# A change to a kernel

A Trainium2 kernel in raw Bass for eight cores. Each change is traced through the code before it is run; then its result is given, and at the end why.

## The inputs

From the reference program:

~~~python
kernel_name = 'mk_flamingo_gated_d1_seqx_r4_c58f4e'
~~~

The reference program's inputs, by name, type and shape, before any split over the cores:

~~~text
x: float32 [4, 1024, 256]
ctx_1024: float32 [4, 77, 256]
mask_BxS2_ff1: float32 [4, 77]
g_xattn: float32 [1]
g_ffn: float32 [1]
L0_xattn_wq: float32 [256, 256]
L0_xattn_wk: float32 [256, 256]
L0_xattn_wv: float32 [256, 256]
L0_xattn_ln_gamma: float32 [256]
L0_xattn_ln_beta: float32 [256]
L0_xattn_dense_w: float32 [256, 256]
L0_xattn_dense_b: float32 [256]
L0_ffn_wqkv: float32 [2, 256, 1536]
L0_ffn_q_scale: float32 [2, 64]
L0_ffn_k_scale: float32 [2, 64]
L0_ffn_wo: float32 [2, 512, 256]
L0_ffn_ln_g: float32 [2, 256]
L0_ffn_ln_b: float32 [2, 256]
L0_ffn_w1: float32 [2, 256, 1364]
L0_ffn_b1: float32 [2, 1364]
L0_ffn_w2: float32 [2, 682, 256]
L0_ffn_b2: float32 [2, 256]
~~~

## The kernel

This version passes the check below. Parts that the changes do not touch are left out, as marked.

~~~python
from contextlib import ExitStack
import numpy as np
import concourse.bass as bass
from concourse import mybir
from concourse.alu_op_type import AluOpType as ALU
ACT = mybir.ActivationFunctionType
AX = mybir.AxisListType
F32 = mybir.dt.float32
BF16 = mybir.dt.bfloat16
F32R = mybir.dt.float32r
P = 128
D = 256
DC = D // P
NB, S = 4, 1024
CTX = 77
LAYERS = 2
EPS5, EPS6 = 1e-5, 1e-6
XH, XD = 16, 16
XHC = P // XD
KVC = P + XHC
ROWS_OF_HEAD = S * XD // D
QT = S // P
H, HD = 8, 64
INNER = H * HD
HP = H // 2
HID = 682
MC = 114
NM = -(-HID // MC)
MW = [MC] * (NM - 1) + [HID - MC * (NM - 1)]
AW = DC * 3 * INNER + HP * D
MASKED = -1e30
NCORES = 8
T = 6
OWN = T - 1
FIRST_OUT = OWN * P
SECOND_AT = S - T * P
XHN = T * P // ROWS_OF_HEAD
# ... lines 38 to 44 left out
def position_tables(first_token):
    half = np.arange(0, HD, 2, dtype=np.float32)
    inv = (np.float32(1.0) / np.float32(10000.0) ** (half / np.float32(HD))).astype(np.float32)
# ... lines 48 to 50 left out
    base = ((half + np.float32(0.4 * HD)) / np.float32(1.4 * HD)).astype(np.float32)
    power = ((t - S // 2) / np.float32(64.0)).astype(np.float32)
    scale = (base[None, :] ** power[:, None]).astype(np.float32)
    scale = np.concatenate([scale, scale], -1)
    cos, sin = np.cos(freqs), np.sin(freqs)
    sign = np.concatenate([np.ones(HD // 2), -np.ones(HD // 2)]).astype(np.float32)
    t4 = np.stack([np.stack([cos * scale, sin * scale * sign], 1),
                   np.stack([cos / scale, sin / scale * sign], 1)], 1).astype(np.float32)
    return np.ascontiguousarray(t4.reshape(T, P, 2, 2, HD).transpose(1, 0, 2, 3, 4))
def masks(second):
    q, k = np.arange(P)[:, None], np.arange(P)[None, :]
    m = np.zeros((P, 2, 2, P), np.float32)
    m[:, :, 0] = np.where(k < q, MASKED, 0.0)[:, None]
    m[:, :, 1] = np.where(k > q, MASKED, 0.0)[:, None]
    if not second:
        m[:, 0, 0] = MASKED
# ... lines 67 to 74 left out
ROW_W = ROW["qk_scale"] + LAYERS * 2 * HD
COL = {"q_gamma": 0, "q_beta": DC, "mask": 2 * DC, "halo": 2 * DC + 1, "ln": 2 * DC + 2}
COL["b1"] = COL["ln"] + LAYERS * 2 * DC
COL_W = COL["b1"] + LAYERS * 2 * NM
def program(nc, ctx_in, x_seq, x_own, xw_in, dw, rows_in, cols_in, kv_rows_in, wqkv, wo, w1, w2,
            tables_in, masks_in, blocks_in, ident_in, out):
    ctx = ExitStack()
    with ctx:
        place = {"": -(-nc.sbuf_base // 64) * 64}
        def sb(name, shape, dt=F32, over=None, skip=0):
            words = int(np.prod(shape[1:])) * (2 if dt == BF16 else 4) // 4
            place[name] = place[over] + 4 * skip if over else place[""]
            if not over:
                place[""] += -(-words * 4 // 32) * 32
            return nc.alloc_sbuf_tensor_at(name, shape, dt, offset=place[name])
        def sem(name):
            return ctx.enter_context(nc.semaphore(name))
        def sems(names):
            return [sem(n) for n in names.split()]
# ... lines 94 to 100 stand in the diff
        attn_hi_sb = sb("attn_hi_sb", [P, AW], F32R)
        attn_lo_sb = sb("attn_lo_sb", [P, AW], F32R)
        attn_w = sb("attn_w", [P, AW], over="attn_lo_sb")
        w1_hi, w1_lo = (sb(n, [P, DC * 2 * HID], F32R) for n in ("w1_hi", "w1_lo"))
        w1_flat = sb("w1_flat", [P, DC * 2 * HID], over="w1_lo")
        w2_s = [sb(n, [MC, NM, D], F32R) for n in ("w2_hi", "w2_lo")]
        w2_in = sb("w2_in", [MC, NM, D], over="w2_lo")
        def attn_views(w):
            return (w[:, 0:DC * 3 * INNER].rearrange("p (c n) -> p c n", c=DC),
                    w[:, DC * 3 * INNER:AW].rearrange("p (c n) -> p c n", c=HP))
        def w1_view(w):
            return w[:, :].rearrange("p (c n) -> p c n", c=DC)
        wqkv_in, wo_in = attn_views(attn_w)
        wqkv_s, wo_s = zip(attn_views(attn_hi_sb), attn_views(attn_lo_sb))
        w1_in, w1_s = w1_view(w1_flat), (w1_view(w1_hi), w1_view(w1_lo))
        tab = sb("tab", [P, LAYERS, T, 2, 2, HD])
        mask_sb = sb("mask_sb", [P, 2, 2, P], BF16)
        XW = T * P + 2
        xT = sb("xT", [P, 2, DC, XW], F32R)
        probs = sb("probs", [P, 2, 4, 2 * P])
        pT = sb("pT", [P, 2, 4, 2, P])
        kH = sb("kH", [P, HP, T, P], F32R)
        spare = sb("spare", [P, HP * T * P])
        kL = sb("kL", [P, HP, T, P], F32R)
        values = sb("values", [P, T, INNER])
        sq = sb("sq", [P, 2, INNER])
        ssum = sb("ssum", [P, 2 * H])
        rn = sb("rn", [P, 2, 2 * H])
# ... lines 129 to 136 stand in the diff
        oraw = sb("oraw", [P, HP, P], over="spare", skip=INNER)
        onorm = sb("onorm", [P, HP, P])
        oT = sb("oT", [P, 2, HP, P], F32R)
        NMAX = GMAX * P
        shifted = sb("shifted", [P, T, P])
        fst = sb("fst", [P, GMAX, 2, 6])
        fmv = sb("fmv", [P, GMAX, 2])
        fve = sb("fve", [P, GMAX])
        frs = sb("frs", [P, GMAX])
        hn = sb("hn", [P, GMAX, D])
        hnT = sb("hnT", [P, DC, NMAX], over="rot")
        hnTh = sb("hnTh", [P, DC, NMAX], F32R, over="rot", skip=DC * NMAX)
        hnTl = sb("hnTl", [P, DC, NMAX], F32R, over="sq")
        hid = sb("hid", [P, NM, NMAX], over="values", skip=INNER)
        hidl = sb("hidl", [P, NM, NMAX], F32R, over="hid")
        hidh = sb("hidh", [P, NM, NMAX], F32R, over="probs")
        gel = sb("gel", [P, 2, NMAX], over="probs", skip=NM * NMAX)
        minus_half = sb("minus_half", [P, 8])
        ones = sb("ones", [P, P])
        ps = [ctx.enter_context(nc.psum_tensor(f"ps{i}", [P, 512], F32)) for i in range(8)]
# ... lines 157 to 168 left out
        xn = sb("xn", [P, XG, D], over="probs")
        xnT = sb("xnT", [P, 2, 2, DC, 2 * P], over="probs", skip=XG * D)
# ... lines 171 to 186 left out
        d_ctx, d_xw, d_rows, d_cols, d_own, d_dense, d_blocks, d_small, d_attn_w, d_output_w, d_tab, d_ffn_w, d_out = sems(
            "d_ctx d_xw d_rows d_cols d_own d_dense d_blocks d_small d_attn_w d_output_w d_tab d_ffn_w d_out")
        d_xq = sems("d_xq0 d_xq1")
        d_shifted = [sem(f"d_shifted{t}") for t in range(T)]
        consts_set, vp_ones, column_zeroed, tanh_done, folded, tab_ready = sems(
            "consts_set vp_ones column_zeroed tanh_done folded tab_ready")
        attn_hi, attn_lo, attn_lo_pool, w1_rounded, w1_split, w2_rounded, w2_split = sems(
            "attn_hi attn_lo attn_lo_pool w1_rounded w1_split w2_rounded w2_split")
        ctxT_ps, ctxT_ready, ctx_projected, ctx_stats, ctx_moments, ctx_var, ctx_rstd, ctx_normed, ctx_features = sems(
            "ctxT_ps ctxT_ready ctx_projected ctx_stats ctx_moments ctx_var ctx_rstd ctx_normed ctx_features")
        key_values_ps, key_values_ready = sems("key_values_ps key_values_ready")
        st_done, mv_done, ve_done, rs_done, std_inverted, normed = (
            {t: sem(f"{t}_{w}") for t in NORM_TILES}
            for w in ("stats", "moments", "var", "rstd", "std_inverted", "normed"))
        beta_added, xT_ps, xT_ready, queries_ps, xqT_ps, relu_ready, qprime_ready, attended = sems(
            "beta_added xT_ps xT_ready queries_ps xqT_ps relu_ready qprime_ready attended")
        z_sums_ready, z_ready, att_ready, attT_ps, attT_ready, dense_done, y_centred, x1_ready, x_ready = sems(
            "z_sums_ready z_ready att_ready attT_ps attT_ready dense_done y_centred x1_ready x_ready")
        halo_normed, ones_set, x1_gated = sems("halo_normed ones_set x1_gated")
        hT_ps, hT_ready, hTlo_ready, v_proj, k_proj, q_proj, v_ready = sems(
            "hT_ps hT_ready hTlo_ready v_proj k_proj q_proj v_ready")
        k_squared, k_summed, k_clipped, k_inverted = sems("k_squared k_summed k_clipped k_inverted")
# ... lines 209 to 216 stand in the diff
            "ffn_stats ffn_moments ffn_var ffn_rstd hn_ready hnT_ps hnT_ready hnT_hi hnT_lo0 hnT_lo1")
        expanded, gelu_ready, hid_ready, hid_hi, hid_lo, contracted, b2_added, summed_out = sems(
            "expanded gelu_ready hid_ready hid_hi hid_lo contracted b2_added summed_out")
        block = ctx.enter_context(nc.Block())
        HALF_SPLIT = ((0, 0), (0, 1), (1, 0))
        def f32(ap):
            return ap.bitcast(F32)
        def attn_parts():
            return [tuple(w[:, :, i * INNER:(i + 1) * INNER] for w in (wqkv_in, *wqkv_s)) for i in range(3)]\
                + [(wo_in, *wo_s)]
        def kv_before(l, t):
            return t if l == 0 else T + t - 1
        def q_before(l, t):
            return l * OWN + t - 1
        def first_tile(l):
            return 0 if l == 0 else 1
        def row(name, width, at=0, parts=P):
# ... lines 234 to 249 left out
            return ps[(2, 6)[k] + i]
        def xqT_bank(k, i):
            return ps[(0, 2)[k] + i]
        def y_bank(t):
            return ps[(0, 1, 2, 3, 7, 4)[t]][:, 0:D]
        def group_width(g):
            return len(GROUPS[g]) * P
        def hnT_bank(g, c):
            return ps[6][:, c * group_width(g):(c + 1) * group_width(g)] if g == 0 else ps[5 - c][:, 0:group_width(g)]
        def hidden_bank(g, m, part):
            if g == 0:
                return ps[(5, 4, 0, 1, 2, 3)[m]][:, part * group_width(g):(part + 1) * group_width(g)]
            return ps[2 * (m % 2) + part][:, 0:group_width(g)]
        def output_bank(t):
# ... lines 264 to 269 stand in the diff
            sp.dma_start(xq[:, 0:XG, :], x_view[:, 0:XG, :]).then_inc(d_xq[0], 16)
            sp.dma_start(ident[:, :], ident_in).then_inc(d_ctx, 16)
            sp.dma_start(ctx_sb[:, :], ctx_in).then_inc(d_ctx, 16)
            sp.dma_start(xw[:, :, :], xw_in).then_inc(d_xw, 16)
            sp.dma_start(xq[:, XG:QT, :], x_view[:, XG:QT, :]).then_inc(d_xq[1], 16)
            sp.dma_start(cols[:, :], cols_in).then_inc(d_cols, 16)
            sp.dma_start(kv_rows[:, :, :], kv_rows_in.partition_broadcast(CTX)).then_inc(d_rows, 16)
            sp.dma_start(rows[:, :], rows_in.partition_broadcast(P)).then_inc(d_rows, 16)
            sp.dma_start(blocks[:, :, :], blocks_in).then_inc(d_blocks, 16)
            sp.dma_start(dw_sb[:, :, :], dw.rearrange("(c p) n -> p c n", p=P)).then_inc(d_dense, 16)
            sp.dma_start(state[:, :, :], x_own.rearrange("(w p) d -> p w d", p=P)).then_inc(d_own, 16)
            def load_qkv_weights(l):
                sp.dma_start(wqkv_in, wqkv[l].rearrange("(c p) n -> p c n", p=P)).then_inc(d_attn_w, 16)
            def load_output_weights(l):
# ... lines 284 to 289 left out
            def load_shifted(l, t):
                half = slice(P, D)
# ... lines 292 to 299 left out
            sp.dma_start(tab[:, 0, :, :, :, :], tables_in).then_inc(d_tab, 16)
# ... lines 301 to 303 left out
                    load_shifted(l, t)
                    if t == T - 3 and l + 1 < LAYERS:
                        sp.wait_ge(q_proj, q_before(l, T - 1) + 1)
                        load_qkv_weights(l + 1)
                if l + 1 < LAYERS:
                    load_output_weights(l + 1)
                    sp.wait_ge(x_ready, T + OWN * (l + 1))
                    load_ffn_weights(l + 1)
            out_view = out.rearrange("(w p) d -> p w d", p=P)
            for t in range(1, T):
                sp.wait_ge(summed_out, t)
                sp.dma_start(out_view[:, t - 1, :], x1[:, t, :]).then_inc(d_out, 16)
            sp.wait_ge(d_out, 16 * OWN)
# ... lines 317 to 323 stand in the diff
            pool.wait_ge(consts_set, 1)
            def inverse_std(t, k, done):
                pool.wait_ge(ve_done[t], k + 1)
                pool.tensor_tensor(rs_of[t, k][:, :], ve_of[t, k][:, :], minus_half[:, 0:NORM_TILES[t][0]], ALU.pow)\
                    .then_inc(done, 1)
            def rstd_and_shift(t, k):
                inverse_std(t, k, std_inverted[t])
                pool.wait_ge(std_inverted[t], k + 1)
                pool.tensor_tensor(nm_of[t, k][:, :], nm_of[t, k][:, :], rs_of[t, k][:, :], ALU.mult)\
                    .then_inc(rs_done[t], 1)
            rstd_and_shift("lnx", 0)
            rstd_and_shift("lnx", 1)
            rstd_and_shift("lnq", 0)
# ... lines 337 to 341 left out
            for t in range(T):
                pool.tensor_tensor(state[:, t, :], state[:, t, :], bT[:, :], ALU.add).then_inc(beta_added, 1)
# ... lines 344 to 354 left out
            def invert_norms(t, n, half, clipped, inverted):
                c = slice(half * H, half * H + H)
                pool.wait_ge(clipped, n + 1)
                pool.tensor_tensor(rn[:, t % 2, c], ssum[:, c], minus_half[:, 0:H], ALU.pow).then_inc(inverted, 1)
            def invert_k(l, t):
                invert_norms(t, kv_before(l, t), 0, k_clipped, k_inverted)
            def invert_q(l, t):
                invert_norms(t, q_before(l, t), 1, q_clipped, q_inverted)
            def rotate_keys(l, t):
# ... lines 364 to 366 left out
                src = khat[:, :].rearrange("p (h d) -> p h d", h=H)
                pool.tensor_tensor(rot[:, 1, 0, :].rearrange("p (h d) -> p h d", h=H), src,
                                   tab[:, l, t:t + 1, 1, 0, :].to_broadcast((P, H, HD)), ALU.mult)
                dst = rot[:, 1, 1, :].rearrange("p (h a e) -> p h a e", h=H, a=2)
                src = khat[:, :].rearrange("p (h a e) -> p h a e", h=H, a=2)
                for a in range(2):
                    ins = pool.tensor_tensor(
                        dst[:, :, 1 - a, :], src[:, :, a, :],
                        tab[:, l, t:t + 1, 1, 1, a * 32:a * 32 + 32].to_broadcast((P, H, 32)), ALU.mult)
                ins.then_inc(k_prod, 1)
            def split_w1(l, piece, pieces):
                width = DC * 2 * HID // pieces
                part = slice(piece * width, (piece + 1) * width)
                pool.wait_ge(d_ffn_w, (l + 1) * 16 * 3)
                pool.tensor_tensor(w1_hi[:, part], w1_flat[:, part], ones[:, 0:1].to_broadcast((P, width)), ALU.mult)\
                    .then_inc(w1_rounded, 1)
                pool.wait_ge(w1_rounded, l * pieces + piece + 1)
                pool.tensor_tensor(w1_lo[:, part], w1_flat[:, part], f32(w1_hi[:, part]), ALU.subtract)\
                    .then_inc(w1_split, 1)
            def split_w2(l):
                parts = ((slice(0, MC), slice(0, NM - 1)), (slice(0, MW[-1]), slice(NM - 1, NM)))
                for r, m in parts:
                    width = (m.stop - m.start) * D
                    pool.tensor_tensor(w2_s[0][r, m, :].rearrange("p m n -> p (m n)"),
                                       w2_in[r, m, :].rearrange("p m n -> p (m n)"),
                                       ones[r, 0:1].to_broadcast((r.stop, width)), ALU.mult).then_inc(w2_rounded, 1)
# ... lines 393 to 404 left out
            def add_b2(l, g):
                for t in GROUPS[g]:
# ... lines 407 to 409 left out
                    pool.tensor_tensor(state[:, t, :], state[:, t, :], row("b2", D, l * D), ALU.add).then_inc(b2_added, 1)
# ... lines 411 to 450 left out
        def _(act):
            act.wait_ge(ctxT_ps, 1)
            act.activation(ctxT[:, :, 0:CTX], ps[5][:, 0:D].rearrange("p (c t) -> p c t", c=DC)[:, :, 0:CTX],
                           ACT.Copy).then_inc(ctxT_ready, 1)
            def normalise(t, k, src, dst):
                for j in range(NORM_TILES[t][0]):
                    act.wait_ge(rs_done[t], k + 1)
                    act.activation(dst(j), src(j), ACT.Identity, bias=nm_of[t, k][:, j:j + 1],
                                   scale=rs_of[t, k][:, j:j + 1]).then_inc(normed[t], 1)
            def x_in(k):
                normalise("lnx", k, lambda j: xq[:, XG * k + j, :], lambda j: xn[:, j, :])
                for i in range(2):
                    act.wait_ge(xT_ps, 2 * k + i + 1)
                    act.activation(xnT[:, k, i, :, :], xT_bank(k, i)[:, :].rearrange("p (c t) -> p c t", c=DC), ACT.Copy)\
# ... lines 465 to 467 left out
            def q_out(k):
                for i in range(2):
                    act.wait_ge(xqT_ps, 2 * k + i + 1)
                    act.wait_ge(d_cols, 16)
                    a0 = (2 * k + i) * 2 * P // XD
                    for c in range(DC):
                        act.activation(reluT[:, c, :, :, a0:a0 + 2 * P // XD],
                                       xqT_bank(k, i)[:, c * D:(c + 1) * D].rearrange("p (a i m) -> p m i a", i=2, m=QT),
                                       ACT.Relu, bias=col("q_beta", c), scale=col("q_gamma", c)).then_inc(relu_ready, 1)
            def round_attn(l):
                act.wait_ge(d_attn_w, (l + 1) * 16)
                for loaded, hi, _ in attn_parts()[0:3]:
                    act.activation(hi, loaded, ACT.Copy).then_inc(attn_hi, 1)
            def round_output(l):
                act.wait_ge(d_output_w, (l + 1) * 16)
                for loaded, hi, _ in attn_parts()[3:4]:
# ... lines 484 to 489 stand in the diff
                q_in(k)
                q_out(k)
            round_attn(0)
            round_output(0)
            for n in range(XHN // 4):
                act.wait_ge(attT_ps, n + 1)
                act.activation(attT[:, :, 4 * n:4 * n + 4, :],
                               ps[4 + n][:, :].rearrange("p (h i a) -> p i h a", h=4, i=2), ACT.Copy).then_inc(attT_ready, 1)
            def inner_input(k):
                for j in range(YG):
                    t = k * YG + j
                    act.wait_ge(rs_done["lnf"], k + 1)
                    ins = act.activation(state[:, t, :], x1[:, t, :], ACT.Identity, bias=nm_of["lnf", k][:, j:j + 1],
                                         scale=rs_of["lnf", k][:, j:j + 1])
                    if t == 0:
                        ins.then_inc(halo_normed, 1)
                        act.wait_ge(halo_normed, 1)
                        ins = act.activation(state[:, t, :], state[:, t, :], ACT.Copy, scale=col("halo"))
                    ins.then_inc(x_ready, 1)
            def copy_hT(l, t):
                act.wait_ge(hT_ps, kv_before(l, t) + 1)
                act.activation(xT[:, 0, :, 1 + t * P:1 + (t + 1) * P], ps[6][:, 0:D].rearrange("p (c t) -> p c t", c=DC),
                               ACT.Copy).then_inc(hT_ready, 1)
# ... lines 513 to 518 left out
                n = q_before(l, t)
                act.wait_ge(q_summed, n)
                act.wait_ge(q_prod, n + 1)
                act.activation(sq[:, 1, :], ps[4][:, :], ACT.Square).then_inc(q_squared, 1)
            def copy_v(l, t):
                act.wait_ge(v_proj, kv_before(l, t) + 1)
                act.activation(values[:, value_slot(l, t), :], v_bank(t)[:, :], ACT.Copy).then_inc(v_ready, 1)
            def round_q(l, t):
                act.wait_ge(qT_ps, q_before(l, t) + 1)
                act.activation(qS[:, 0, :, :], ps[4][:, :].rearrange("p (h t) -> p h t", h=HP), ACT.Copy).then_inc(q_hi, 1)
            def round_k(l, t):
                act.wait_ge(kT_ps, kv_before(l, t) + 1)
                act.activation(kH[:, :, t, :], kT_bank(t)[:, :].rearrange("p (h t) -> p h t", h=HP), ACT.Copy)\
                   .then_inc(k_hi, 1)
# ... lines 533 to 544 stand in the diff
                act.wait_ge(pv_done, 2 * n)
                for i in range(2):
                    ins = act.activation(pT[:, a, 2 * i:2 * i + 2, :, :],
                                         ps[2 * a + i][:, :].rearrange("p (h b q) -> p h b q", h=2, b=2), ACT.Copy)
                ins.then_inc((pTA_ready, pTB_ready)[a], 1)
            def copy_o(l, t):
                n = q_before(l, t)
                act.wait_ge(pv_done, 2 * n + 2)
                act.wait_ge(on_ready, n)
                act.activation(oraw[:, :, :], ps[7][:, :].rearrange("p (h t) -> p h t", h=HP), ACT.Copy).then_inc(o_copied, 1)
            def step(l, t):
                if t > 1:
                    copy_o(l, t - 1)
                exps(l, t, 0)
# ... lines 559 to 569 left out
            def copy_hnT(l, g):
                act.wait_ge(expanded, (l * NG + g) * 2 * NM)
                for c in range(DC):
                    act.wait_ge(hnT_ps, (l * NG + g) * DC + (DC if g == 0 else c + 1))
                    act.activation(hnT[:, c, 0:group_width(g)], hnT_bank(g, c), ACT.Identity,
                                   bias=col("ln", l * 2 * DC + DC + c), scale=col("ln", l * 2 * DC + c)).then_inc(hnT_ready, 1)
            def gelu(l, g, m):
                act.wait_ge(expanded, (l * NG + g) * 2 * NM + 2 * m + (2 if g == 0 else 1))
                act.wait_ge(hid_ready, (l * NG + g) * NM + (m - 1 if m else 0))
                act.activation(gel[0:MW[m], m % 2, 0:group_width(g)], hidden_bank(g, m, 0)[0:MW[m]], ACT.Gelu,
                               bias=col("b1", l * 2 * NM + NM + m, parts=MW[m])).then_inc(gelu_ready, 1)
# ... lines 581 to 587 left out
            for l in range(LAYERS):
# ... lines 589 to 612 left out
                act.wait_ge(pv_done, 2 * q_before(l, T - 1) + 1)
# ... lines 614 to 630 left out
        def _(pe):
            pe.wait_ge(d_ctx, 32)
            for c in range(DC):
                mm = pe.transpose(ps[5][:, c * P:c * P + CTX], ctx_sb[:, c * P:(c + 1) * P], ident[0:CTX, 0:CTX])
# ... lines 635 to 647 left out
            def transposes_x(k):
                for i in range(2):
                    for jj in range(2):
                        pe.wait_ge(normed["lnx"], XG * k + 2 * i + jj + 1)
                        for c in range(DC):
                            mm = pe.transpose(xT_bank(k, i)[:, c * D + jj * P:c * D + (jj + 1) * P],
                                              xn[:, 2 * i + jj, c * P:(c + 1) * P], ident[:, :])
# ... lines 655 to 664 left out
            def transposes_q(k):
                for i in range(2):
                    for jj in range(2):
                        pe.wait_ge(normed["lnq"], XG * k + 2 * i + jj + 1)
                        for c in range(DC):
                            mm = pe.transpose(xqT_bank(k, i)[:, c * D + jj * P:c * D + (jj + 1) * P],
                                              qn[:, 2 * i + jj, c * P:(c + 1) * P], ident[:, :])
# ... lines 672 to 682 left out
            def transposes_att():
                pe.wait_ge(att_ready, QT)
                for h in range(XHN):
                    mm = pe.transpose(ps[4 + h // 4][:, h % 4 * P:(h % 4 + 1) * P],
                                      att[:, h, :, :].rearrange("p m e -> p (m e)"), ident[:, :])
                    if h % 4 == 3:
                        mm.then_inc(attT_ps, 1)
            def dense():
                heads = P // ROWS_OF_HEAD
                for t in range(T):
# ... lines 693 to 695 left out
                    for c in range(DC):
                        mm = pe.matmul(y_bank(t),
                                       attT[:, c, t * heads:(t + 1) * heads, :].rearrange("p h a -> p (h a)"),
                                       dw_sb[:, c, :], start=(c == 0), stop=False)
                    pe.wait_ge(ones_set, 1)
                    mm = pe.matmul(y_bank(t), ones[0:1, :], row("dense_b", D, parts=1), start=False, stop=True)
                    mm.then_inc(dense_done, 1)
            transposes_x(0)
            queries(0)
            transposes_x(1)
            project_context()
            queries(1)
            transposes_q(0)
            transposes_q(1)
            key_values()
            pe.wait_ge(key_values_ready, 1)
            attend(0)
# ... lines 713 to 719 stand in the diff
                    pe.wait_ge(after, count)
                for c in range(DC):
                    mm = pe.transpose(ps[6][:, c * P:(c + 1) * P], state[:, t, c * P:(c + 1) * P], ident[:, :])
                mm.then_inc(hT_ps, 1)
            def project(l, t, i, bank, done):
                pe.wait_ge(hTlo_ready, kv_before(l, t) + 1)
                for c in range(DC):
                    at = t * P + 1 - c
                    for n, (a, b) in enumerate(HALF_SPLIT):
                        mm = pe.matmul(bank[:, :], xT[:, a, c, at:at + P], wqkv_s[b][:, c, i * INNER:(i + 1) * INNER],
                                       start=(c == n == 0), stop=(c == DC - 1 and n == 2))
                mm.then_inc(done, 1)
            def project_q(l, t):
# ... lines 733 to 737 left out
            def transpose_rotated(l, i, bank, done):
                for hp in range(HP):
                    for a in range(2):
                        mm = pe.matmul(bank[:, hp * P:(hp + 1) * P], rot[:, i, a, hp * P:(hp + 1) * P],
                                       ident[:, :], start=(a == 0), stop=(a == 1), is_transpose=True)
                mm.then_inc(done, 1)
            def transpose_q(l, t):
                pe.wait_ge(q_prod, q_before(l, t) + 1)
                pe.wait_ge(q_squared, q_before(l, t) + 1)
                transpose_rotated(l, 0, ps[4], qT_ps)
            def transpose_k(l, t):
                pe.wait_ge(k_prod, kv_before(l, t) + 1)
                transpose_rotated(l, 1, kT_bank(t), kT_ps)
# ... lines 751 to 759 stand in the diff
                    pe.wait_ge(k_hi, kv_before(l, t) + 1)
                    pe.wait_ge(k_lo, kv_before(l, t) + 1)
                for j in range(2):
# ... lines 763 to 778 stand in the diff
                pe.wait_ge((pTA_ready, pTB_ready)[a], n + 1)
                pe.wait_ge(o_copied, n)
                if a == 0:
                    pe.wait_ge(v_ready, kv_before(l, t) + 1)
                for j in range(2):
                    hp = 2 * a + j
                    for b in range(2):
                        for half in range(2):
                            h = 2 * hp + half
                            mm = pe.matmul(ps[7][half * HD:(half + 1) * HD, hp * P:(hp + 1) * P],
                                           values[:, value_slot(l, t - 1 + b), h * HD:(h + 1) * HD],
                                           pT[:, a, 2 * half + j, b, :], start=(b == 0), stop=(b == 1))
                mm.then_inc(pv_done, 1)
            def spread_linv(l, t):
                pe.wait_ge(linv_wide_ready, q_before(l, t) + 1)
                for hp in range(HP):
                    mm = pe.transpose(linv_bank(t)[:, hp * P:(hp + 1) * P],
                                      linv_wide[:, hp * P:(hp + 1) * P], ident[:, :])
# ... lines 797 to 832 left out
            def transpose_hn(l, g):
                if g:
                    pe.wait_ge(hid_ready, (l * NG + g - 1) * NM + 2)
                for c in range(DC):
                    for j, t in enumerate(GROUPS[g]):
                        pe.wait_ge(hn_ready, q_before(l, t) + 1)
                        mm = pe.transpose(hnT_bank(g, c)[:, j * P:(j + 1) * P], hn[:, j, c * P:(c + 1) * P], ident[:, :])
                    mm.then_inc(hnT_ps, 1)
            def expand(l, g, m):
# ... lines 842 to 844 left out
                for part, off in ((0, HID), (1, 0)):
                    bank = hidden_bank(g, m, part)
                    for c in range(DC):
                        pe.wait_ge((hnT_lo0, hnT_lo1)[c], base + 1)
                        w = slice(off + m * MC, off + m * MC + MW[m])
# ... lines 850 to 935 left out
        def _(dve):
            dve.memset(ones[:, :], 1.0).then_inc(ones_set, 1)
            dve.memset(vp[:, :, P:KVC], 1.0).then_inc(vp_ones, 1)
            def stats(t, k, src, eps):
# ... lines 940 to 946 left out
                dve.tensor_scalar(nm_of[t, k][:, :], mv_of[t, k][:, :, 0], -1.0, None, ALU.mult)
                dve.tensor_scalar(ve_of[t, k][:, :], mv_of[t, k][:, :, 1], eps, None, ALU.add).then_inc(ve_done[t], 1)
# ... lines 949 to 954 left out
            def context_stats():
# ... lines 956 to 962 left out
                dve.tensor_scalar(cve[:, :], cmv[:, :, 1], EPS6, None, ALU.add).then_inc(ctx_var, 1)
            def context_features():
# ... lines 965 to 967 left out
                for i in range(2):
                    dve.tensor_scalar(kvh[:, i, :], ps[4][0:CTX, i * D:(i + 1) * D], cmv[:, i, 0:1], crs[:, i:i + 1],
                                      ALU.subtract, ALU.mult).then_inc(ctx_normed, 1)
                dve.wait_ge(ctx_normed, 2)
                dve.tensor_tensor(kvh[:, :, :], kvh[:, :, :], kv_rows[:, 0:1, :].to_broadcast((CTX, 2, D)), ALU.mult)\
                   .then_inc(ctx_normed, 1)
                dve.wait_ge(ctx_normed, 3)
                dve.tensor_tensor(kvh[:, :, :], kvh[:, :, :], kv_rows[:, 1:2, :].to_broadcast((CTX, 2, D)), ALU.add)\
                   .then_inc(ctx_normed, 1)
                dve.wait_ge(ctx_normed, 4)
                dve.tensor_scalar(kp[:, :], kvh[:, 0, :], 0.0, EPS6, ALU.max, ALU.add).then_inc(ctx_normed, 1)
                dve.wait_ge(ctx_normed, 5)
                em = col("mask", parts=CTX)
                dve.tensor_scalar(kp[:, :], kp[:, :], em, None, ALU.mult).then_inc(ctx_features, 1)
                dve.wait_ge(vp_ones, 1)
                dve.tensor_scalar(vp[:, :, 0:P], kvh[:, 1, :].rearrange("p (c e) -> p c e", c=DC), em, None, ALU.mult)\
                   .then_inc(ctx_features, 1)
            def mask_key_values():
                dve.wait_ge(key_values_ps, 1)
                dve.wait_ge(d_blocks, 16)
                dve.tensor_tensor(kvs[:, :, :], ps[5][:, 0:DC * KVC].rearrange("p (c n) -> p c n", c=DC),
                                  blocks[:, :, :], ALU.mult).then_inc(key_values_ready, 1)
            def add_eps(s):
                dve.wait_ge(relu_ready, 2 * 4)
                dve.tensor_scalar(qTs[:, :, XG * s:XG * s + XG, :],
                                  reluT[:, :, XG * s:XG * s + XG, :, :].rearrange("p c m i a -> p c m (i a)"),
                                  EPS6, None, ALU.add).then_inc(qprime_ready, 1)
            def divide(s):
                def heads(j):
                    return ps[4 + j][:, 0:DC * KVC].rearrange("p (c n) -> p c n", c=DC)
                own = [min(XHC, XHN - c * XHC) for c in range(DC)]
                for j in range(XG):
                    n = XG * s + j
                    dve.wait_ge(attended, n + 1)
                    for c in range(DC):
                        ins = dve.tensor_scalar(zinv[:, n, c * XHC:c * XHC + own[c]], heads(j)[:, c, P:P + own[c]], EPS6, None,
                                                ALU.add)
                    ins.then_inc(z_sums_ready, 1)
# ... lines 1006 to 1008 left out
                    for c in range(DC):
                        ins = dve.tensor_tensor(
                            att[:, c * XHC:c * XHC + own[c], n, :],
                            heads(j)[:, c, 0:own[c] * XD].rearrange("p (h e) -> p h e", h=own[c]),
                            zinv[:, n, c * XHC:c * XHC + own[c]].unsqueeze(2).to_broadcast((P, own[c], XD)), ALU.mult)
                    ins.then_inc(att_ready, 1)
# ... lines 1015 to 1017 left out
            def centre(k):
                for j in range(YG):
                    t = k * YG + j
                    dve.scalar_tensor_tensor(out=x1[:, t, :], in0=y_bank(t), scalar=mv_of["lno", k][:, j, 0:1], in1=gT[:, :],
                                             op0=ALU.subtract, op1=ALU.mult).then_inc(y_centred, 1)
            def residual(k):
                dve.wait_ge(beta_added, T)
                dve.wait_ge(rs_done["lno"], k + 1)
                dve.wait_ge(y_centred, (k + 1) * YG)
                for j in range(YG):
                    t = k * YG + j
                    dve.scalar_tensor_tensor(out=x1[:, t, :], in0=x1[:, t, :], scalar=rs_of["lno", k][:, j:j + 1],
                                             in1=state[:, t, :], op0=ALU.mult, op1=ALU.add).then_inc(x1_ready, 1)
                dve.wait_ge(x1_ready, (k + 1) * YG)
                stats("lnf", k, lambda j: x1[:, k * YG + j, :], EPS5)
            def scale_tables(l):
                dve.wait_ge(d_tab, 16)
# ... lines 1035 to 1042 stand in the diff
            q_stats(0)
            context_stats()
            dve.wait_ge(tanh_done, 1)
            dve.tensor_scalar(gT[:, :], row("gamma", D), tanh_g[:, 0:1], None, ALU.mult)
            dve.tensor_scalar(bT[:, :], row("beta", D), tanh_g[:, 0:1], None, ALU.mult).then_inc(folded, 1)
            q_stats(1)
            context_features()
            mask_key_values()
            add_eps(0)
            add_eps(1)
            divide(0)
            divide(1)
            scale_tables(1)
            scale_tables(0)
            def split_hT(l, t):
                n = kv_before(l, t)
                dve.wait_ge(hT_ready, n + 1)
                part = slice(1 + t * P, 1 + (t + 1) * P)
                dve.tensor_tensor(xT[:, 1, :, part], ps[6][:, 0:D].rearrange("p (c t) -> p c t", c=DC),
                                  f32(xT[:, 0, :, part]), ALU.subtract).then_inc(hTlo_ready, 1)
# ... lines 1063 to 1068 left out
            def sum_squares(l, n, half, squared, summed, clipped):
                c = slice(half * H, half * H + H)
                dve.wait_ge(squared, n + 1)
                dve.tensor_reduce(ssum[:, c], sq[:, half, :].rearrange("p (h d) -> p h d", h=H), AX.X, ALU.add)\
                   .then_inc(summed, 1)
                dve.wait_ge(summed, n + 1)
                dve.wait_ge((k_inverted, q_inverted)[half], n)
                dve.tensor_scalar(ssum[:, c], ssum[:, c], 1e-24, (1.0, 1.0 / 64.0)[half], ALU.max, ALU.mult)\
# ... lines 1077 to 1081 left out
            def rotate(l, t, i, src, done):
                dve.tensor_tensor(rot[:, i, 0, :].rearrange("p (h d) -> p h d", h=H), src.rearrange("p (h d) -> p h d", h=H),
                                  tab[:, l, t:t + 1, i, 0, :].to_broadcast((P, H, HD)), ALU.mult)
                dst = rot[:, i, 1, :].rearrange("p (h a e) -> p h a e", h=H, a=2)
                src = src.rearrange("p (h a e) -> p h a e", h=H, a=2)
                for a in range(2):
                    ins = dve.tensor_tensor(
                        dst[:, :, 1 - a, :], src[:, :, a, :],
                        tab[:, l, t:t + 1, i, 1, a * 32:a * 32 + 32].to_broadcast((P, H, 32)), ALU.mult)
                ins.then_inc(done, 1)
# ... lines 1092 to 1099 left out
            def normalise_keys(l, t):
                n = kv_before(l, t)
                dve.wait_ge(k_inverted, n + 1)
                dve.wait_ge(k_prod, n)
                dve.tensor_tensor(khat[:, :].rearrange("p (h d) -> p h d", h=H),
                                  k_bank(t)[:, :].rearrange("p (h d) -> p h d", h=H),
                                  rn[:, t % 2, 0:H].unsqueeze(2).to_broadcast((P, H, HD)), ALU.mult).then_inc(khat_ready, 1)
            def split_q(l, t):
                dve.wait_ge(q_hi, q_before(l, t) + 1)
                dve.tensor_tensor(qS[:, 1, :, :], ps[4][:, :].rearrange("p (h t) -> p h t", h=HP), f32(qS[:, 0, :, :]),
                                  ALU.subtract).then_inc(q_lo, 1)
            def split_k(l, t):
                dve.wait_ge(k_hi, kv_before(l, t) + 1)
                dve.tensor_tensor(kL[:, :, t, :], kT_bank(t)[:, :].rearrange("p (h t) -> p h t", h=HP), f32(kH[:, :, t, :]),
# ... lines 1114 to 1128 stand in the diff
            def invert_sums(l, t):
                n = q_before(l, t)
                dve.wait_ge(exped, 8 * n + 8)
                dve.reciprocal(linv[:, :], lsum[:, t % 2, :]).then_inc(linv_ready, 1)
                dve.wait_ge(linv_ready, n + 1)
                dve.wait_ge(linv_spread, n)
                dve.tensor_copy(linv_wide[:, :].rearrange("p (h d) -> p h d", h=H),
                                linv[:, :].unsqueeze(2).to_broadcast((P, H, HD))).then_inc(linv_wide_ready, 1)
            def normalise_o(l, t):
                n = q_before(l, t)
                dve.wait_ge(linv_spread, n + 1)
                dve.wait_ge(o_copied, n + 1)
                dve.tensor_tensor(onorm[:, :, :], oraw[:, :, :],
                                  linv_bank(t)[:, :].rearrange("p (h t) -> p h t", h=HP), ALU.mult).then_inc(on_ready, 1)
# ... lines 1143 to 1150 left out
            def group_var(l, g):
# ... lines 1152 to 1156 left out
                dve.tensor_scalar(fve[:, 0:n], fmv[:, 0:n, 1], EPS5, None, ALU.add).then_inc(ffn_var, 1)
            def group_apply(l, g):
# ... lines 1159 to 1161 left out
                for j, t in enumerate(GROUPS[g]):
                    dve.tensor_scalar(hn[:, j, 0:P], state[:, t, 0:P], fmv[:, j, 0:1], frs[:, j:j + 1],
                                      ALU.subtract, ALU.mult)
                    dve.tensor_scalar(hn[:, j, P:D], shifted[:, t, :], fmv[:, j, 0:1], frs[:, j:j + 1],
                                      ALU.subtract, ALU.mult).then_inc(hn_ready, 1)
# ... lines 1167 to 1197 left out
            def gate(l, g, m):
# ... lines 1199 to 1202 left out
                dve.scalar_tensor_tensor(out=hid[0:MW[m], m, 0:width], in0=hidden_bank(g, m, 1)[0:MW[m]],
                                         scalar=col("b1", l * 2 * NM + m, parts=MW[m]), in1=gel[0:MW[m], m % 2, 0:width],
                                         op0=ALU.add, op1=ALU.mult).then_inc(hid_ready, 1)
                dve.wait_ge(hid_ready, base * NM + m + 1)
                dve.tensor_copy(hidh[0:MW[m], m, 0:width], hid[0:MW[m], m, 0:width]).then_inc(hid_hi, 1)
            def add_output(l, t):
                n = q_before(l, t)
                if l + 1 < LAYERS:
                    dve.wait_ge(b2_added, n + 1)
                    dve.wait_ge(contracted, n + 1)
                    dve.tensor_tensor(state[:, t, :], output_bank(t), state[:, t, :], ALU.add).then_inc(x_ready, 1)
                else:
                    dve.wait_ge(x1_gated, t)
                    dve.wait_ge(contracted, n + 1)
                    dve.scalar_tensor_tensor(out=x1[:, t, :], in0=output_bank(t), scalar=tanh_g[:, 1:2],
                                             in1=x1[:, t, :], op0=ALU.mult, op1=ALU.add).then_inc(summed_out, 1)
            def gate_state(l, t):
                dve.wait_ge(b2_added, q_before(l, t) + 1)
                dve.scalar_tensor_tensor(out=x1[:, t, :], in0=state[:, t, :], scalar=tanh_g[:, 1:2], in1=x1[:, t, :],
                                         op0=ALU.mult, op1=ALU.add).then_inc(x1_gated, 1)
# ... lines 1223 to 1306 left out
def kernel(x, ctx_1024, mask_BxS2_ff1, g_xattn, g_ffn, L0_xattn_wq, L0_xattn_wk, L0_xattn_wv, L0_xattn_ln_gamma,
# ... lines 1308 to 1311 left out
    x, context, mask = np.asarray(x), np.asarray(ctx_1024), np.asarray(mask_BxS2_ff1)
# ... lines 1313 to 1323 left out
    shared = {"dw": np.asarray(L0_xattn_dense_w), "rows": rows, "wqkv": np.asarray(L0_ffn_wqkv), "wo": np.asarray(L0_ffn_wo),
              "w1": np.asarray(L0_ffn_w1), "w2": np.asarray(L0_ffn_w2), "blocks": block_diagonal(),
              "ident": np.eye(P, dtype=np.float32)}
    in_maps = []
    for core in range(NCORES):
        b, second = divmod(core, 2)
        first_head = SECOND_AT // ROWS_OF_HEAD if second else XH - P // ROWS_OF_HEAD
        heads = [(first_head + h) % XH for h in range(XH)]
        def by_head(a):
            parts = a.reshape(a.shape[:-1] + (XH, XD))
            return np.concatenate([parts[..., h, :] for h in heads], -1)
# ... lines 1335 to 1337 left out
        own = x[b, SECOND_AT:] if second else np.concatenate([np.zeros((P, D), np.float32), x[b, :OWN * P]])
        in_maps.append(shared | {
            "ctx": context[b], "x_seq": x[b], "x_own": own,
            "xw": xw.reshape(DC, P, 3 * D).transpose(1, 0, 2),
            "cols": np.concatenate([columns(gamma_h, P), columns(beta_h, P), columns(mask[b], CTX), halo, *ln_cols, *b1_cols], 1),
# ... lines 1343 to 1348 left out
    names = ("ctx", "x_seq", "x_own", "xw", "dw", "rows", "cols", "kv_rows", "wqkv", "wo", "w1", "w2",
             "tables", "masks", "blocks", "ident")
# ... lines 1351 to 1357 left out
~~~

## The check

Each version is built for the chip and then run in the instruction-level simulator with its race detector on. The run must end, and the outputs must be finite and agree with the reference within bounds. A version can fail by a data race, a semaphore race, a deadlock, NaN or inf, wrong values, a read of memory that it has not written, or a refusal by the build. The simulator fills memory that was never written with NaN and refuses most reads of bytes that still belong to an earlier tile.

## Change 1, to the kernel above

~~~diff
--- before.py
+++ after.py
@@ -94,7 +94,6 @@
         state = sb("state", [P, T, D])
         x1 = sb("x1", [P, T, D])
         ident = sb("ident", [P, P])
-        identb = sb("identb", [P, P], BF16)
         rows = sb("rows", [P, ROW_W])
         cols = sb("cols", [P, COL_W])
         tanh_g = sb("tanh_g", [P, 2])
@@ -129,8 +128,7 @@
         khat = sb("khat", [P, INNER])
         rot = sb("rot", [P, 2, 2, INNER])
         qS = sb("qS", [P, 2, HP, P], F32R)
-        negmax = sb("negmax", [P, 2, H])
-        rowmax = sb("rowmax", [P, 2, H])
+        minus_max = sb("minus_max", [P, 2, H])
         lsum = sb("lsum", [P, 2, H])
         linv = sb("linv", [P, H])
         linv_wide = sb("linv_wide", [P, INNER], over="spare")
@@ -209,8 +207,8 @@
         q_squared, q_summed, q_clipped, q_inverted = sems("q_squared q_summed q_clipped q_inverted")
         q_prod, khat_ready, k_prod, qT_ps, kT_ps, q_hi, q_lo, k_hi, k_lo = sems(
             "q_prod khat_ready k_prod qT_ps kT_ps q_hi q_lo k_hi k_lo")
-        scored, maxed, bias_ready, exped, pT_ps, pTA_ready, pTB_ready, pv_done = sems(
-            "scored maxed bias_ready exped pT_ps pTA_ready pTB_ready pv_done")
+        mask_ready, scored, maxed, exped, pT_ps, pTA_ready, pTB_ready, pv_done = sems(
+            "mask_ready scored maxed exped pT_ps pTA_ready pTB_ready pv_done")
         linv_ready, linv_wide_ready, linv_spread, o_copied, on_ready, oT_ready, oTlo_ready, wo_done, x_attn = sems(
             "linv_ready linv_wide_ready linv_spread o_copied on_ready oT_ready oTlo_ready wo_done x_attn")
         ffn_stats, ffn_moments, ffn_var, ffn_rstd, hn_ready, hnT_ps, hnT_ready, hnT_hi, hnT_lo0, hnT_lo1 = sems(
@@ -264,6 +262,10 @@
             return ps[{1: 7, 2: 6, 3: 7, 4: 0, 5: 1}[t]][:, 0:D]
         def value_slot(l, t):
             return t if l == 0 else max(t - 1, 0)
+        def head_of(a, o):
+            return 4 * a + 2 * (o // 2) + o % 2
+        def score_of(a, o):
+            return ps[2 * a + o % 2][:, o // 2 * D:(o // 2 + 1) * D]
         @block.sync
         def _(sp):
             x_view = x_seq.rearrange("(w p) d -> p w d", p=P)
@@ -317,7 +319,6 @@
         @block.gpsimd
         def _(pool):
             pool.dma_start(mask_sb[:, :, :, :], masks_in).then_inc(d_small, 16)
-            pool.dma_start(identb[:, :], ident_in).then_inc(d_small, 16)
             pool.memset(f32(xT[:, 0, 1, 0:1]), 0.0)
             pool.memset(f32(xT[:, 1, 1, 0:1]), 0.0).then_inc(column_zeroed, 1)
             pool.memset(minus_half[:, :], -0.5).then_inc(consts_set, 1)
@@ -484,6 +485,8 @@
                     act.activation(hi, loaded, ACT.Copy).then_inc(attn_hi, 1)
             x_in(0)
             x_in(1)
+            act.wait_ge(d_small, 16)
+            act.activation(mask_sb[:, :, :, :], mask_sb[:, :, :, :], ACT.Copy, scale=-1.0).then_inc(mask_ready, 1)
             act.wait_ge(d_rows, 32)
             act.activation(tanh_g[:, :], row("gates", 2), ACT.Tanh).then_inc(tanh_done, 1)
             for k in range(2):
@@ -533,12 +536,11 @@
             def exps(l, t, a):
                 n = q_before(l, t)
                 act.wait_ge(pT_ps, 2 * n)
-                for i in range(4):
-                    h = 4 * a + 2 * (i % 2) + i // 2
-                    act.wait_ge(bias_ready, 4 * n + 2 * a + i // 2 + 1)
-                    act.activation(probs[:, a, i, :], ps[2 * a + i // 2][:, (i % 2) * D:(i % 2 + 1) * D], ACT.Exp,
-                                   scale=rn[:, t % 2, H + h:H + h + 1], bias=negmax[:, t % 2, h:h + 1],
-                                   accum_out=lsum[:, t % 2, h:h + 1]).then_inc(exped, 1)
+                for o in range(4):
+                    h = head_of(a, o)
+                    act.wait_ge(maxed, 8 * n + 4 * a + o + 1)
+                    act.activation(probs[:, a, o, :], score_of(a, o), ACT.Exp, scale=-1.0,
+                                   bias=minus_max[:, t % 2, h:h + 1], accum_out=lsum[:, t % 2, h:h + 1]).then_inc(exped, 1)
             def copy_pT(l, t, a):
                 n = q_before(l, t)
                 act.wait_ge(pT_ps, 2 * n + a + 1)
@@ -713,7 +715,6 @@
             attend(1)
             transposes_att()
             dense()
-            pe.wait_ge(d_small, 32)
             def transpose_h(l, t, after, count):
                 pe.wait_ge(x_ready, inputs_ready(l, t))
                 if count:
@@ -751,9 +752,6 @@
             def score(l, t, a):
                 n = q_before(l, t)
                 pe.wait_ge((pTA_ready, pTB_ready)[a], n)
-                mask = mask_sb[:, min(t - 1, 1):min(t - 1, 1) + 1, :, :].rearrange("p x b k -> p x (b k)")
-                for i in range(2):
-                    pe.matmul(ps[2 * a + i][:, :], identb[:, :], mask.to_broadcast((P, 2, D)), start=True, stop=False)
                 if a == 0:
                     pe.wait_ge(q_hi, n + 1)
                     pe.wait_ge(q_lo, n + 1)
@@ -763,16 +761,16 @@
                     for part, (b, keys) in enumerate(((0, kH), (1, kH), (0, kL))):
                         for i in range(2):
                             own = slice(HD * i, HD * i + HD)
-                            mm = pe.matmul(ps[2 * a + i][:, j * D:(j + 1) * D], qS[own, b, 2 * a + j, :],
-                                           keys[own, 2 * a + j, t - 1:t + 1, :], start=False, stop=(j == 1 and part == 2))
-                            if j == 1 and part == 2:
+                            mm = pe.matmul(score_of(a, 2 * j + i), qS[own, b, 2 * a + j, :],
+                                           keys[own, 2 * a + j, t - 1:t + 1, :], start=(part == 0), stop=(part == 2))
+                            if part == 2:
                                 mm.then_inc(scored, 1)
             def transpose_p(l, t, a):
-                for i in range(4):
-                    pe.wait_ge(exped, 8 * q_before(l, t) + 4 * a + 2 * (i // 2) + 2)
+                for o in range(4):
+                    pe.wait_ge(exped, 8 * q_before(l, t) + 4 * a + o + 1)
                     for b in range(2):
-                        c = (2 * (i % 2) + b) * P
-                        mm = pe.transpose(ps[2 * a + i // 2][:, c:c + P], probs[:, a, i, b * P:(b + 1) * P], ident[:, :])
+                        c = (o // 2 * 2 + b) * P
+                        mm = pe.transpose(ps[2 * a + o % 2][:, c:c + P], probs[:, a, o, b * P:(b + 1) * P], ident[:, :])
                 mm.then_inc(pT_ps, 1)
             def weigh(l, t, a):
                 n = q_before(l, t)
@@ -1035,8 +1033,9 @@
                 for i in range(2):
                     scale = row("qk_scale", HD, (l * 2 + i) * HD).unsqueeze(1)
                     for a in range(2):
-                        ins = dve.tensor_tensor(tab[:, l, :, i, a, :], tab[:, 0, :, i, a, :],
-                                                scale.to_broadcast((P, T, HD)), ALU.mult)
+                        ins = dve.scalar_tensor_tensor(out=tab[:, l, :, i, a, :], in0=tab[:, 0, :, i, a, :],
+                                                       scalar=(-1.0, 1.0)[i], in1=scale.to_broadcast((P, T, HD)),
+                                                       op0=ALU.mult, op1=ALU.mult)
                 ins.then_inc(tab_ready, 1)
             x_stats(0)
             x_stats(1)
@@ -1114,15 +1113,15 @@
                                   ALU.subtract).then_inc(k_lo, 1)
             def row_max(l, t, a):
                 n = q_before(l, t)
-                for i in range(2):
-                    heads = slice(4 * a + i, 4 * a + i + 3, 2)
-                    dve.wait_ge(scored, 4 * n + 2 * a + i + 1)
-                    dve.tensor_reduce(rowmax[:, t % 2, heads], ps[2 * a + i][:, :].rearrange("p (j k) -> p j k", j=2),
-                                      AX.X, ALU.max, negate=True).then_inc(maxed, 1)
-                    dve.wait_ge(maxed, 4 * n + 2 * a + i + 1)
-                    dve.wait_ge(q_inverted, n + 1)
-                    dve.tensor_tensor(negmax[:, t % 2, heads], rowmax[:, t % 2, heads],
-                                      rn[:, t % 2, H + heads.start:H + heads.stop:2], ALU.mult).then_inc(bias_ready, 1)
+                dve.wait_ge(q_inverted, n + 1)
+                dve.wait_ge(mask_ready, 1)
+                mask = mask_sb[:, min(t - 1, 1), :, :].rearrange("p b k -> p (b k)")
+                for o in range(4):
+                    h = head_of(a, o)
+                    dve.wait_ge(scored, 8 * n + 4 * a + o + 1)
+                    dve.tensor_tensor_reduce(out=score_of(a, o), in0=score_of(a, o), in1=mask,
+                                             scale=rn[:, t % 2, H + h:H + h + 1], scalar=-MASKED, op0=ALU.add, op1=ALU.min,
+                                             accum_out=minus_max[:, t % 2, h:h + 1]).then_inc(maxed, 1)
             def add_to_state(l, t):
                 dve.wait_ge(wo_done, q_before(l, t) + 1)
                 dve.tensor_tensor(state[:, t, :], ps[6][:, 0:D], state[:, t, :], ALU.add).then_inc(x_attn, 1)
~~~

### Trace

1. The hunks, in order.
 - SBUF: `identb` goes. `negmax` and `rowmax` become one `minus_max [P,2,H]`, so the footprint shrinks.
 - Semaphores: `bias_ready` goes and `mask_ready` arrives.
 - Helpers: `head_of(a,o)` and `score_of(a,o)` (bank `2a+o%2`, columns `(o//2)*256`).
 - Pool: the `identb` DMA goes, so the printed increments of `d_small` drop from 32 to 16.
 - ACT: `mask_sb` is negated in place. `exps` runs in order o, waits on `maxed`, and uses `scale=-1.0`.
 - PE: the `d_small` wait goes, the mask matmuls go, `score` has one start/stop group per head, and `transpose_p` waits per head.
 - DVE: `scale_tables` negates the q tables. `row_max` becomes one `tensor_tensor_reduce` per head, reading and writing PSUM.

2. Does the negation close arithmetically? `scalar=(-1.0, 1.0)[i]` negates both the cos (a=0) and sin (a=1) tables for i=0, so rotated q is -q and the PSUM scores are -s. The mask becomes 0 or +1e30. DVE adds the mask, applies rn, and takes a min starting from `-MASKED` = 1e30, which gives -max. Exp then sees `-1.0*out + minus_max` = s - max. Whether rn multiplies before or after the add, a masked entry stays hugely positive and its exp is 0. `scale_tables(1)` runs before `scale_tables(0)`, so layer 1 still reads the unscaled table. The values agree.

3. Do head and column indices match? For a=0, o=0..3 gives banks 0,1,0,1, columns 0,0,256,256 and `head_of` 0,1,2,3. PE writes `score_of(a, 2*j+i)` from q pair `2a+j`, half i, hence head `4a+2j+i`, which equals `head_of`. The old probs slot order was heads 0,2,1,3; the new one is o order. `transpose_p` puts o=0 in bank 0 block 0, o=2 in bank 0 block 1, o=1 in bank 1 block 0. `copy_pT` sends bank i, block h to slot 2i+h. `weigh` reads slot `2*half+j`, so head 2j+half sits in bank half, block j. This agrees.

4. Who writes the mask before DVE reads it? Pool's DMA adds 16 to `d_small`; ACT does `act.wait_ge(d_small, 16)`, negates, and increments `mask_ready`; DVE does `dve.wait_ge(mask_ready, 1)`. PE no longer reads the mask or `identb`, so its removed wait protected nothing that remains in the printed lines. Closed.

5. Counts of `scored` and `maxed`. Each (n,a) gives four increments of each, and the two calls give 8 per n. For n=0, a=0 DVE waits 1,2,3,4; for a=1 it waits 5..8; n=1 begins at 9. A middle value, n=4, a=1, o=2, is 32+4+2+1=39. At the last, n=9, a=1, o=3, the wait is 72+4+3+1=80, and 10 tiles × 8 is 80. ACT's `maxed` wait has the same form, and `exped` still reaches 8n+8. Each has one producing engine. No count strands a wait.

6. Operand legality. `tensor_tensor_reduce` has one PSUM tensor input (`in0`), a BF16 SBUF mask, a [P,1] rn and an fp32 PSUM output. The Trainium skill's PSUM page permits one PSUM tensor input for VectorE and 4-byte PSUM writes. The Trainium skill does not describe this builder call's treatment of a pointer `scale`, so that remains a small unknown. The `scalar_tensor_tensor` operands are in SBUF and agree in shape.

7. Accumulation bits. In bank 2a, the j=0 group runs parts 0, 1, 2 with `start=(part == 0)`, and only then does j=1 open its group. The second start clears the whole bank's written bits, but j=0 is finished and its data stays. The interleaved i uses the other bank. No partial sum is lost.

8. Does anything now share a bank while another engine is in it? Take l=0, t=1, n=0, a=0. PE finishes j=0, part 2, i=0 and increments `scored` to 1. Its following matmuls are j=0, part 2, i=1 into bank 1, then j=1, part 0, i=0 into `score_of(0, 2)`, which is bank 0, columns 256:512. Two more parts follow in that bank.

 DVE waits for `8*0+0+0+1` = 1 and may then start `tensor_tensor_reduce` on `score_of(0, 0)`, bank 0, columns 0:256, all 128 partitions. PE has no wait inside j=1 on `maxed`, and DVE's wait of 1 does not cover the third `scored` increment. So PE writes bank 0 while DVE reads and writes bank 0 on the same quadrants, with nothing between them.

9. Could disjoint columns excuse this? The Trainium skill's PSUM page says the collision is by bank and 32-partition quadrant, that a different address in the same bank still collides, and that the hardware neither arbitrates nor stalls. Disjoint columns do not help.

 Could `q_inverted` or `mask_ready` hold DVE back until PE finishes? Neither depends on `scored`. `q_inverted` comes from Pool after the squared sums, upstream of the scores, and `mask_ready` is long set. They may delay one trip by chance, but they order nothing.

10. How did the old code avoid it? It incremented only at `if j == 1 and part == 2`, once per bank after the last write there. DVE's wait of `4n+2a+i+1` thus admitted it to a finished bank, and `transpose_p` waited for both exps of a bank (`2 * (i // 2) + 2`). Both protections belong to the replaced lines.

11. The other pairs in the same banks. `exps` o=0 needs only `maxed` ≥ 1 and reads bank 0, columns 0:256. DVE continues to o=1 and then o=2, again bank 0, without waiting for `exped`, so ACT and DVE can meet in bank 0. `transpose_p` o=0 needs only `exped` ≥ 1 and writes bank 0, columns 0:256, while DVE or ACT may be on o=2 in columns 256:512. At o=2, `exped` ≥ 3 orders only that head. Byte-wise each head is ordered by `scored`, `maxed`, `exped`; bank-wise none of the three pairs is.

12. Reuse across trips. Within a layer, `minus_max[:, t % 2]` is rewritten two tiles later. Before that, PE's next `score` waits on `pTA_ready` or `pTB_ready` ≥ n, which ACT raises after the older exps in its own order. `rn` now has DVE as its attention reader; `invert_norms` at t+2 waits on `q_clipped`, a DVE increment. Most of the call order is left out, so this is not closed fully, but nothing printed breaks it.

13. Weighing. Arithmetic, head order, mask readiness and counts hold. The bank sharing of step 8 is met first, at the very first `score`/`row_max` pair: PE goes straight on to j=1 in a bank DVE has just been admitted to. The ACT–DVE and PE–DVE meetings of step 11 follow. The operand form of the reduce is a lesser doubt. The forecast is a PSUM bank conflict reported as a race.

Verdict before the run: it fails with a data race (chance of passing: 17 in 100).

### Result

The version failed with a data race.

~~~text
PsumBankConflict: PSUM bank conflict (core 0): DVE READ(ps0) and the earlier PE WRITE(ps0) both use PSUM bank 0, partitions 0-31, and nothing orders them: the earlier instruction is PE instruction #177 and engine DVE is only synchronized with PE instructions through #171.
Prior Instruction I-1450 :  PE Matmult out=[dt.float32@ps0_set+256:[[512, 128], [1, 256]]] in=[dt.float32r@kL_71_set+768:[[3072, 64], [1, 256]], dt.float32r@qS_78_set+128:[[1024, 64], [1, 128]]] start_tensor_calc=False stop_tensor_calc=True tile_size=(64, 128) tile_position=(0, 0)  update:S[scored]++1
Current Instruction I-3771 : DVE TENSOR_TENSOR_REDUCE_ADD_MIN wait:S[scored]>=1 out=[dt.float32@ps0_set:[[512, 128], [1, 256]], dt.float32@minus_max_79_set+8:[[16, 128], [1, 1]]] in=[dt.float32@ps0_set:[[512, 128], [1, 256]], dt.bfloat16@mask_sb_65_set:[[512, 128], [1, 256]], 1000000000000000000000000000000, dt.float32@rn_75_set+24:[[32, 128], [1, 1]]] isa_opcode=174 verify=True op_name=TENSOR_TENSOR_REDUCE_ADD_MIN rd1_en=True subdim=0 shape=CustomDveShape.TTSS imm2=0.0 row=1 perf_max=0 stateful=False 
~~~

## Trying a fix

Steps 8 and 11 found it: `S[scored]>=1` admits DVE to `ps0` columns 0:256, while PE #177 writes `ps0_set+256` and DVE is synchronized only through #171. DVE, ACT and PE must each wait for the bank's second head, count `o % 2 + 3`, before entering.

~~~diff
--- before.py
+++ after.py
@@ -539,5 +539,5 @@
                 for o in range(4):
                     h = head_of(a, o)
-                    act.wait_ge(maxed, 8 * n + 4 * a + o + 1)
+                    act.wait_ge(maxed, 8 * n + 4 * a + o % 2 + 3)
                     act.activation(probs[:, a, o, :], score_of(a, o), ACT.Exp, scale=-1.0,
                                    bias=minus_max[:, t % 2, h:h + 1], accum_out=lsum[:, t % 2, h:h + 1]).then_inc(exped, 1)
@@ -768,5 +768,5 @@
             def transpose_p(l, t, a):
                 for o in range(4):
-                    pe.wait_ge(exped, 8 * q_before(l, t) + 4 * a + o + 1)
+                    pe.wait_ge(exped, 8 * q_before(l, t) + 4 * a + o % 2 + 3)
                     for b in range(2):
                         c = (o // 2 * 2 + b) * P
@@ -1119,5 +1119,5 @@
                 for o in range(4):
                     h = head_of(a, o)
-                    dve.wait_ge(scored, 8 * n + 4 * a + o + 1)
+                    dve.wait_ge(scored, 8 * n + 4 * a + o % 2 + 3)
                     dve.tensor_tensor_reduce(out=score_of(a, o), in0=score_of(a, o), in1=mask,
                                              scale=rn[:, t % 2, H + h:H + h + 1], scalar=-MASKED, op0=ALU.add, op1=ALU.min,
~~~

For o = 0..3 the waits become 3, 4, 3, 4 within each group of four increments, so a bank passes whole from PE to DVE, to ACT and back to PE. None exceeds four, and no producer waits for its own consumer, so no deadlock arises. The fused reduce and per-head groups stay. The remaining risk is a fault the first message hid: reuse of `rn` in left-out call order, or the reduce's pointer `scale`. Chance of passing: 85 in 100.

The patched version passed the check.

The pass confirms that the three waits together order the bank sharing; no hunk was tested alone, and the patched version was not run on a chip. The patch cures the fault, giving up overlap of work on one head with other work on its bank. The forecast's "no producer waits for its own consumer" is false: `score` waits for `pTA_ready`, but only at n, the previous tile's count. Its `rn` risk was a guess at left-out order.

## Why change 1 failed

The deciding rule is in the message and on the PSUM page that step 9 names: a bank and quadrant shared by two unordered engines conflicts, even at disjoint columns. The page measures error 1004 and wrong reads, so a chip is exposed too. Before the change, `if j == 1 and part == 2` raised `scored` once per bank, after its last matmul, and `transpose_p` waited for both exps of the bank.

The trace in hindsight. The forecast was right, and step 8 decided it: the same two accesses, at the first tile.

Step 9, "upstream of the scores": no printed wait puts `q_inverted` before `score`; `transpose_q` waits for `q_squared`. Its conclusion stands.

Step 11, "`exped` ≥ 3 orders only that head": ACT issues in order o, so 3 counts o=0, 1 and 2, both heads of bank 0.

Step 11's further pairs (ACT–DVE, PE after `exped`) follow from the printed waits but are not named by the message; the patched version orders them. Its pass also settles step 6's doubt that the build takes a pointer `scale`. Step 12 rested partly on left-out call order.

To carry over. When a change moves a semaphore increment from once per PSUM bank to once per part of it, such as a head, check whether any other engine may still read or write the same quadrants of that bank after the earlier increment, even at other columns.
